# A change to a kernel

A Trainium2 kernel in raw Bass for eight cores. Each change is traced through the code before it is run; then its result is given, and at the end why.

## The inputs

From the reference program:

~~~python
kernel_name = 'mk_adj_preln_d2_adj_r2_8a7747'
~~~

The reference program's inputs, by name, type and shape, before any split over the cores:

~~~text
x: float32 [1354, 128]
adj: float32 [1354, 1354]
L0_gnn_weight: float32 [128, 128]
L0_gnn_bias: float32 [128]
L1_gnn_Wq: float32 [1024, 128]
L1_gnn_Wk: float32 [1024, 128]
L1_gnn_Wv: float32 [1024, 128]
L1_gnn_Wo: float32 [128, 1024]
~~~

## The kernel

This version passes the check below. Parts that the changes do not touch are left out, as marked.

~~~python
import struct
import concourse.bass as bass
from concourse import mybir
from contextlib import ExitStack
F32 = mybir.dt.float32
F16 = mybir.dt.float16
ALU = mybir.AluOpType
ACT = mybir.ActivationFunctionType
AX_X = mybir.AxisListType.X
N, D, H = 1354, 128, 8
P = 128
CORES = 8
C = D * H
HEADS = D // CORES
EXTRA = 96
TILES = -(-N // P)
# ... lines 17 to 19 left out
PADN = TILES * P
ROWPAD = TILES * ROWS
LEADROWS = 11
OUTROWS = 170
MINE = 182
HALF = MINE // 2
# ... lines 26 to 30 left out
Z = 4
ZW = D // Z
# ... lines 33 to 35 left out
MAX_NORM = 1.0 - 0.004
ARTANH_CLIP = 1.0 - 2.0 ** -23
ARTANH_MAX_NORM = 3.1063029
SCALE = float(D) ** -0.5
# ... lines 40 to 46 stand in the diff
ADDED_AT = EDGES[2] - ADDED
EXP_COLS = [(a, b - a) for a, b in zip(EDGES, EDGES[1:])]
SUMW = 339
SUM_COLS = [(c * SUMW, min(SUMW, N - c * SUMW)) for c in range(4)]
SLOTS = 3
LAST_BLOCK, EDGE = divmod(D + (HEADS - 1) * N, D)
LAST_COLS = [(max(0, g * SLOTS * D - EDGE), min(N, (g + 1) * SLOTS * D - EDGE)) for g in range(4)]
# ... lines 54 to 56 left out
VROW = H + 1
LEAD = 4
WARM_COLS = 4 * [BANK] + 5 * [2 * D] + 3 * [D] + 3 * [2 * D]
EXTRA_SUMS = ((0, 2), (2, 6), (6, TILES))
EXPS_AFTER = ((6,), (2, 5, 6))
# ... lines 62 to 68 stand in the diff
GROUPS = (0, P // 2)
SPLIT_ROWS = 4 * H
SCORE_ROWS = P // 2
MAX_ROWS = SCORE_ROWS - 1
# ... lines 73 to 75 left out
LAST_LAG = 2
QUIET = (HEADS - 1) * TILES - LEAD
OUT_ROWS = [HALF, LAST_BLOCK - HALF]
EARLY_ROWS = 64
# ... lines 80 to 90 stand in the diff
def stream_at(h):
    return LEADROWS * D + (h - 1) * N
def queries(h):
    return (0, N) if h else (N - EXTRA, EXTRA)
def order_of_maxima():
    order = [(h, s) for h in range(1, HEADS + 1) for s in range(TILES)]
# ... lines 97 to 101 left out
def parts_before(h):
    return len(EXTRA_TILES) + (h - 1) * 2 * TILES if h else 0
def lag_at(g):
    return max(LAST_LAG, LAG - max(0, g - QUIET + 1))
def sums_beside(h, i):
    g = (h - 1) * TILES + i
    return [(1 + n // TILES, n % TILES) for n in range(max(0, g - lag_at(g - 1)), g - lag_at(g) + 1)]
def sums_before(h):
    return 1 + (h - 1) * TILES if h else 0
def build_block(nc, x, x_mine, adj_t, adj_mine, w0_t, bias, carry, wqk, wv, wo, earlier, out):
    ctx = ExitStack()
    with ctx:
        def sb(name, shape, dt=F32):
# ... lines 115 to 117 left out
        def sem(name):
            return ctx.enter_context(nc.semaphore(name))
        q_split = nc.dram_tensor("q_split", (2 * H, STREAM), F16, kind="Internal").ap()
        k_split = nc.dram_tensor("k_split", (2 * H, STREAM), F16, kind="Internal").ap()
# ... lines 122 to 125 left out
        adj = adj_sb[:].rearrange("p (t n) -> p t n", t=TILES)
        ring = sb("ring", [P, TILES * N])
        probs = [ring[:, t * N:(t + 1) * N] for t in range(TILES)]
# ... lines 129 to 146 left out
        x_rows = sb("x_rows", [P, TILES, D])
# ... lines 148 to 164 left out
        block_t = sb("block_t", [P, Z, MINE])
        carry_sb = sb("carry_sb", [P, 2 * Z])
        v_stage = [sb(f"v_stage{k}", [P, D * VROW]) for k in range(2)]
        neg_adj_max = sb("neg_adj_max", [P, TILES])
        key_weight = sb("key_weight", [P, TILES])
        neg_row_top = sb("neg_row_top", [P, 1])
        neg_top = sb("neg_top", [P, 1])
# ... lines 172 to 178 stand in the diff
        wo_sb = sb("wo_sb", [P, H, D])
        earlier_sb = sb("earlier_sb", [P, 2])
        ident = sb("ident", [P, P])
        wpair_sb = sb("wpair_sb", [P, H, D // 2])
        diff = [sb(f"diff{b}", [P, LEAD_PAIRS]) for b in range(2)]
        q_ops = [sb(f"q_ops{b}", [P, PADN], F16) for b in range(3)]
        k_ops = [sb(f"k_ops{b}", [P, PADN], F16) for b in range(3)]
        pair_ops = [sb(f"pair_ops{b}", [P, LEAD_PAIRS], F16) for b in range(3)]
# ... lines 187 to 194 left out
        o_rows = [sb(f"o_rows{i}", [P, VROW, D]) for i in range(2)]
        recip_sum = sb("recip_sum", [P, 2, D])
        o_t = sb("o_t", [P, H, MINE])
        y_rows = mine_sup
        s_ps = ps("s_ps", [P, 4, BANK])
# ... lines 200 to 205 stand in the diff
        proj_bank = [t_ps[:, b, :] for b in range(3)] + [o_ps[:]] + [s_ps[:, b, :] for b in range(3)]
        dot_ps = o_ps[:, 0:TILES]
        adj_ps = s_ps[:, 3, :]
        x_loaded, w0_loaded, bias_loaded, w_loaded = sem("x_loaded"), sem("w0_loaded"), sem("bias_loaded"), sem("w_loaded")
        adj_loaded = [sem(f"adj_loaded{i}") for i in range(3)]
        adj_mine_loaded, mine_loaded, wo_loaded = sem("adj_mine_loaded"), sem("mine_loaded"), sem("wo_loaded")
        ident_set, pads_set, ones_set, o_pads_set = sem("ident_set"), sem("pads_set"), sem("ones_set"), sem("o_pads_set")
        stat_set, dve_step = sem("stat_set"), sem("dve_step")
        stat_ready, stat_done, scaled = sem("stat_ready"), sem("stat_done"), sem("scaled")
        rows_ready, rows_turned, rows_t_ready = sem("rows_ready"), sem("rows_turned"), sem("rows_t_ready")
        own_squared, mine_ready, mine_turned, kept_ready, blocks_ready = sem("own_squared"), sem("mine_ready"), sem("mine_turned"), sem("kept_ready"), sem("blocks_ready")
# ... lines 217 to 223 stand in the diff
        v_stored = [sem(f"v_stored{i}") for i in range(len(STORES))]
        ops_loaded = [sem(f"ops_loaded{b}") for b in range(3)]
        v_loaded = [sem(f"v_loaded{b}") for b in range(2)]
        neg_max_placed = [sem(f"neg_max_placed{b}") for b in range(2)]
        diff_ready, relu_ready = sem("diff_ready"), sem("relu_ready")
        singles_ready, singles_maxed = sem("singles_ready"), sem("singles_maxed")
        evens_ready, pairs_maxed = sem("evens_ready"), sem("pairs_maxed")
        neg_max_ready = sem("neg_max_ready")
        shifted_ready, exp_done = sem("shifted_ready"), sem("exp_done")
        first_ready, first_done = sem("first_ready"), sem("first_done")
# ... lines 234 to 240 stand in the diff
        PADS = 3 * 5 + 4
        def ops_of(h):
            return 8 * 16 * (h // 3 + 1)
# ... lines 244 to 247 left out
        def after_tile(h, i):
            ahead, s = h + 1 + (i + LEAD) // TILES, (i + LEAD) % TILES
            return (ahead, s) if ahead <= HEADS else None
        def pairs_of(m):
            return LEAD_PAIRS if m < len(FIRST_MAXIMA) else PAIRS
        def max_ps(m):
            first = m <= TILES
# ... lines 255 to 261 stand in the diff
        def tile_behind(h, i):
            g = (h - 1) * TILES + i + 1
            return (1 + g // TILES, g % TILES) if g < HEADS * TILES else None
        def pairs_beside(h, i):
            before = tile_before(h, i)
            return after_tile(*before) if before else FIRST_MAXIMA[-1]
        def quiet_before(h, i):
            return max(0, (h - 1) * TILES + i - QUIET)
        def placing(h, g):
            row = q_ops[h % 3][g + MAX_ROWS:g + SCORE_ROWS, :]
            return (row[:, 0:ROWS * TILES], neg_max[h % 2][0:ROWS, :]) if h else (row[:, 0:EXTRA], neg_max[0][0:EXTRA, 0:1])
        MAXIMA = order_of_maxima()
# ... lines 274 to 276 left out
        def _(sp):
            sp.dma_start(x_rows[:], x.rearrange("(p t) d -> p t d", t=TILES)).then_inc(x_loaded, 16)
            sp.dma_start(w0_sb[:, 0:D], w0_t).then_inc(w0_loaded, 16)
            sp.dma_start(bias_b[:], bias.to_broadcast([P, D])).then_inc(bias_loaded, 16)
            sp.dma_start(adj_mine_sb, adj_mine.rearrange("(p t) r -> p t r", t=TILES)).then_inc(adj_mine_loaded, 16)
            sp.dma_start(mine_x[0:HALF, :, :], x_mine.rearrange("(s p) d -> p s d", s=2)).then_inc(mine_loaded, 16)
            sp.dma_start(carry_sb[:], carry.to_broadcast([P, 2 * Z])).then_inc(mine_loaded, 16)
            sp.dma_start(wqk_sb, wqk.rearrange("p (w h j) -> p w h j", w=2, h=H)).then_inc(w_loaded, 16)
            sp.dma_start(wv_sb, wv).then_inc(w_loaded, 16)
            for i, (t0, t1) in enumerate(((0, 4), (4, 8), (8, TILES))):
                sp.dma_start(adj[:, t0:t1, :], adj_t.rearrange("(p t) n -> p t n", t=TILES)[:, t0:t1, :]).then_inc(adj_loaded[i], 16)
            sp.dma_start(wo_sb[:], wo.rearrange("p (h d) -> p h d", h=H)).then_inc(wo_loaded, 16)
            sp.dma_start(earlier_sb[:], earlier).then_inc(wo_loaded, 16)
            def load_keys(h, g):
                b, first = h % 3, stream_at(h)
                for r in (g, g + 2 * H):
                    sp.dma_start(k_ops[b][r:r + 2 * H, 0:N], k_split[:, first:first + N]).then_inc(ops_loaded[b], 16)
            def load_operands(h):
                b, first = h % 3, stream_at(h)
# ... lines 296 to 299 left out
                for g in GROUPS:
                    sp.dma_start(q_ops[b][g:g + SPLIT_ROWS, 0:n], q_src).then_inc(ops_loaded[b], 16)
# ... lines 302 to 306 left out
                for r in (0, 2 * H):
                    sp.dma_start(pair_ops[b][r:r + 2 * H, :], pair_split[:, first // 2:first // 2 + LEAD_PAIRS]).then_inc(ops_loaded[b], 16)
                load_keys(h, GROUPS[0])
            def load_v(h):
                b, first = h % 2, stream_at(h)
                src = v_rows[first:first + LASTROW, :].rearrange("(p t) c -> p (t c)", t=TILES)
                sp.dma_start(v_sb[b][0:FULL, :], src).then_inc(v_loaded[b], 16)
                sp.dma_start(v_sb[b][FULL:ROWS, 0:VROW], v_rows[first + LASTROW:first + N, :]).then_inc(v_loaded[b], 16)
# ... lines 315 to 358 left out
            for h in range(1, HEADS + 1):
                sp.wait_ge(shifted_ready, parts_before(h))
# ... lines 361 to 371 left out
                if h == HEADS - 2:
# ... lines 373 to 375 left out
                    sp.dma_start(o_rows[0][0:1, :, D - EXTRA:D], blocks[0:1, :, D - EXTRA:D]).then_inc(o_early, 16)
                    sp.dma_start(o_rows[0][1:HALF, :, :], blocks[1:HALF, :, :]).then_inc(o_early, 16)
                elif h == HEADS - 1:
                    for early in (HEADS - 3, HEADS - 2):
                        sp.wait_ge(sums_stored[early % 2], stored_of(early))
                    sp.dma_start(o_rows[1][0:LATE_BLOCK - HALF, :, :], blocks[HALF:LATE_BLOCK, :, :]).then_inc(o_loaded, 16)
                elif h == HEADS:
                    c0, w = SUM_COLS[3]
# ... lines 384 to 386 left out
                    sp.dma_start(o_rows[1][LATE_BLOCK - HALF:OUT_ROWS[1], :, :], blocks[LATE_BLOCK:LAST_BLOCK, :, :]).then_inc(o_loaded, 16)
            for n, (i, rows, _) in enumerate(Y_PARTS):
                first, last = (max(r, LEADROWS) if i == 0 else min(r, OUTROWS + LEADROWS - HALF) for r in (rows.start, rows.stop))
                at = i * HALF - LEADROWS
                sp.wait_ge(y_added, n + 1)
                sp.dma_start(out[at + first:at + last, :], y_rows[first:last, i, :]).then_inc(out_stored, 16)
            sp.wait_ge(out_stored, 16 * len(Y_PARTS))
        @block.gpsimd
        def _(pool):
            nc.gpsimd.memset(ident[:], 0.0).then_inc(ident_set, 1)
# ... lines 397 to 400 left out
            nc.gpsimd.memset(o_rows[0][:], 1.0).then_inc(o_pads_set, 1)
# ... lines 402 to 407 left out
            pads = [buf[:, N:PADN] for buf in k_ops] + [buf[:].bitcast(F32) for buf in q_ops + pair_ops] + [buf[:] for buf in v_sb + part_max]
            for part in pads:
                nc.gpsimd.memset(part, 0.0).then_inc(pads_set, 1)
            nc.gpsimd.memset(o_t[:], 0.0).then_inc(o_pads_set, 1)
            pool.wait_ge(xt_ready, len(ROW_BANKS))
            tt, ts = nc.gpsimd.tensor_tensor, nc.gpsimd.tensor_scalar
            A = slice(0, ROWS)
# ... lines 415 to 449 stand in the diff
            def weigh_v(h):
                pool.wait_ge(v_loaded[h % 2], 32 * (h // 2 + 1))
                rows = v_sb[h % 2][A, 0:TILES * VROW].rearrange("p (t c) -> p t c", c=VROW)
                tt(rows, rows, key_weight[A, :].unsqueeze(2).to_broadcast([ROWS, TILES, VROW]), ALU.mult).then_inc(v_weighted, 1)
            pool.wait_ge(key_weight_ready, 1)
            for h in range(2):
                weigh_v(h)
            for c, (t0, t1) in enumerate(EXTRA_TILES):
                pool.wait_ge(exp_done, c + 1)
                part = probs_extra[A, t0:t1, :]
                tt(part, part, adj[A, t0:t1, N - EXTRA:N], ALU.mult).then_inc(extra_probs, 1)
            for h in range(1, HEADS + 1):
# ... lines 462 to 468 stand in the diff
        M = slice(0, HALF)
        def st(name, n=TILES):
            return stat[A, at_stat[name], 0:n]
# ... lines 472 to 485 left out
        def _(act):
# ... lines 487 to 492 left out
            def load_table(func):
                act.wait_ge(ones_set, 3)
                if tables[0]:
                    act.wait_ge(table_loaded, tables[0])
                tables[0] += 1
# ... lines 498 to 504 stand in the diff
            exps = [0]
            def next_exp(parts=2):
                for _ in range(min(parts, 2 * TILES - exps[0])):
                    exp_part(exps[0] // 2, exps[0] % 2)
                    exps[0] += 1
            for b, t0, n in ROW_BANKS:
                act.wait_ge(rows_turned, b + 1)
                nc.scalar.activation(rows_t[:, t0:t0 + n, :], s_ps[:, b, 0:n * D].rearrange("p (t r) -> p t r", r=D)[:, :, 0:ROWS],
# ... lines 513 to 530 left out
            for i in range(n):
                nc.scalar.activation(xt[A, t0 + i, 0:D], t_ps[A, b, i * D:(i + 1) * D], ACT.Copy,
                                     scale=stat[A, at_stat["c1"], t0 + i:t0 + i + 1]).then_inc(xt_last, 1)
# ... lines 534 to 547 left out
            for z in range(1, Z):
                nc.scalar.activation(block_t[:, z, :].rearrange("p (s r) -> p s r", s=2),
                                     s_ps[:, 2, 0:2 * D].rearrange("p (s r) -> p s r", r=D)[:, :, 0:HALF], ACT.Relu,
                                     scale=carry_sb[:, Z + z:Z + z + 1]).then_inc(kept_ready, 1)
# ... lines 552 to 563 left out
            def relu_diff(h, s):
                m = TURN[h, s]
                act.wait_ge(diff_ready, m + 1)
                if m >= 2:
                    act.wait_ge(pairs_maxed, m - 1)
                nc.scalar.activation(diff[m % 2][:, 0:pairs_of(m)], max_ps(m)[0][0], ACT.Relu).then_inc(relu_ready, 1)
# ... lines 570 to 572 left out
                for c in range(7):
                    high_part(k, c)
                    if c in EXPS_AFTER[k]:
                        next_exp()
# ... lines 577 to 583 stand in the diff
                for i in range(2):
                    for p in range(2):
                        if LOW_AT[i][p] == k:
                            copy_turned(i, p)
            for u, (h, s) in enumerate(FIRST_MAXIMA):
                relu_diff(h, s)
                next_exp(2 if u < 2 else 1)
                if u == TILES + 2:
                    act.wait_ge(neg_top_ready, 1)
                    act.wait_ge(adj_max_ready, TILES)
                    nc.scalar.activation(key_weight[A, :], neg_adj_max[A, :], ACT.Exp, bias=neg_top[A], scale=-2.0).then_inc(key_weight_ready, 1)
                    for c, (t0, t1) in enumerate(EXTRA_TILES):
                        act.wait_ge(shifted_ready, c + 1)
                        nc.scalar.activation(probs_extra[A, t0:t1, :], t_ps[A, c, 0:(t1 - t0) * EXTRA].rearrange("p (t u) -> p t u", u=EXTRA),
                                             ACT.Exp, scale=SCALE).then_inc(exp_done, 1)
            for h in range(1, HEADS + 1):
                for i in range(TILES):
                    if h >= 2:
                        act.wait_ge(tile_summed, sums_before(h - 1) + i + 1)
                    elif i == TILES - 1:
                        act.wait_ge(tile_summed, 1)
                    if (h, i) == (1, LATE_TILE):
# ... lines 606 to 620 stand in the diff
                    copy_turned_at((h - 1) * TILES + i - QUIET)
            copy_turned_at(LAST_QUIET)
            act.wait_ge(tile_summed, sums_before(HEADS + 1))
# ... lines 624 to 626 left out
        def _(dve):
# ... lines 628 to 638 left out
            tt, ts, stt = nc.vector.tensor_tensor, nc.vector.tensor_scalar, nc.vector.scalar_tensor_tensor
            recip = nc.vector.reciprocal
# ... lines 641 to 647 left out
            for b, t0, n in ROW_BANKS:
                stt(out=centred[A, t0:t0 + n, :], in0=st("mean2")[:, t0:t0 + n].unsqueeze(2).to_broadcast([ROWS, n, D]), scalar=-0.5,
                    in1=x_rows[A, t0:t0 + n, :], op0=ALU.mult, op1=ALU.add).then_inc(rows_ready, 1)
# ... lines 651 to 731 left out
            for b, t0, n in ROW_BANKS[:-1]:
                tt(xt[A, t0:t0 + n, 0:D], t_ps[A, b, 0:n * D].rearrange("p (t d) -> p t d", d=D),
                   st("c1")[:, t0:t0 + n].unsqueeze(2).to_broadcast([ROWS, n, D]), ALU.mult).then_inc(xt_ready, 1)
            def adj_maximum(t):
                dve.wait_ge(adj_loaded[t // 4], 16)
                nc.vector.tensor_reduce(neg_adj_max[A, t:t + 1], adj[A, t, :], AX_X, ALU.max, negate=True).then_inc(adj_max_ready, 1)
# ... lines 738 to 747 left out
            for s in range(2):
                stt(out=mine_sup[M, s, :], in0=bias_b[M, :], scalar=own("w")[:, s:s + 1], in1=s_ps[M, s, 0:D],
                    op0=ALU.mult, op1=ALU.add).then_inc(sup_ready, 1)
# ... lines 751 to 780 left out
            for s in range(2):
                ts(mine_h[M, s, :], mine_x[M, s, :], own_mv[M, s, 0:1], own("r")[:, s:s + 1], ALU.subtract, ALU.mult).then_inc(mine_ready, 1)
            dve.wait_ge(mine_turned, 1)
            ts(block_t[:, 0, :].rearrange("p (s r) -> p s r", s=2),
               s_ps[:, 0, 0:2 * D].rearrange("p (s r) -> p s r", r=D)[:, :, 0:HALF], 0.0, None, ALU.max).then_inc(blocks_ready, 1)
            dve.wait_ge(blocks_ready, 1)
            for z in range(1, Z):
                dve.wait_ge(kept_ready, z)
                stt(out=block_t[:, z, 0:MINE - 1], in0=block_t[:, 0, 1:MINE], scalar=carry_sb[:, z:z + 1],
                    in1=block_t[:, z, 0:MINE - 1], op0=ALU.mult, op1=ALU.add).then_inc(blocks_ready, 1)
            def low_part(k, c):
                n = BLOCKS[k][1]
                dve.wait_ge(high_done, 7 * k + c + 1)
                part = stage[k][c // 2]
                tt(part[0:n, low_rows(c), :], bank_of(k, c)[0:n, :].rearrange("p (h j) -> p h j", j=D if c < 4 else D // 2),
                   part[0:n, high_rows(c), :], ALU.subtract).then_inc(low_done, 1)
# ... lines 797 to 802 left out
            def single_maximum(h, s):
                m = TURN[h, s]
                dve.wait_ge(singles_ready, m + 1)
                nc.vector.reduce_max(part_max[h % 2][:, s, 1:2], max_ps(m)[0][2], AX_X).then_inc(singles_maxed, 1)
            def pair_maximum(h, s):
                m = TURN[h, s]
                dve.wait_ge(evens_ready, m + 1)
                dve.wait_ge(relu_ready, m + 1)
                d = diff[m % 2][:, 0:pairs_of(m)]
                nc.vector.tensor_tensor_reduce(out=d, in0=max_ps(m)[0][1], in1=d, scale=1.0, scalar=LOWEST, op0=ALU.add, op1=ALU.max,
                                               accum_out=part_max[h % 2][:, s, 0:1]).then_inc(pairs_maxed, 1)
            def join_parts(h):
                b, n = h % 2, max_tiles(h)
                dve.wait_ge(singles_maxed, TURN[h, n - 1] + 1)
                dve.wait_ge(pairs_maxed, TURN[h, n - 1] + 1)
                if h >= 2:
                    dve.wait_ge(neg_max_placed[b], placed_of(h - 2))
# ... lines 820 to 827 stand in the diff
                tt(probs[t][A, c0:c0 + w], third_ps[(h * TILES + t) % 2][A, 0:w], adj[A, t, c0:c0 + w], ALU.mult).then_inc(vec_probs, 1)
            def copy_sums(h):
                dve.wait_ge(tile_summed, sums_before(h + 1))
                if h >= 1:
# ... lines 832 to 845 stand in the diff
                stt(out=o_t[:, heads, at:at + n], in0=turn_ps[:, heads, 0:n], scalar=earlier_sb[:, 0:1], in1=o_t[:, heads, at:at + n],
                    op0=ALU.mult, op1=ALU.add).then_inc(o_t_high, 1)
            def copy_turned_at(k):
                for i in range(2):
                    for p in range(2):
                        if HIGH_AT[i][p] == k:
                            copy_turned(i, p)
            def add_residual(n):
                dve.wait_ge(y_ready, n + 1)
                i, rows, y = Y_PARTS[n]
                tt(y_rows[rows, i, :], mine_x[rows, i, :], y[rows, :], ALU.add).then_inc(y_added, 1)
            for u, (h, s) in enumerate(FIRST_MAXIMA[:1 + TILES]):
# ... lines 858 to 860 left out
                if u == 1:
                    dve.wait_ge(adj_max_ready, TILES)
                    nc.vector.tensor_reduce(neg_row_top[A], neg_adj_max[A], AX_X, ALU.min).then_inc(row_top_ready, 1)
# ... lines 864 to 868 left out
                elif u == 8:
                    dve.wait_ge(top_spread, 1)
                    ts(neg_top[:], adj_ps[:, P:P + 1], 2.0, None, ALU.mult).then_inc(neg_top_ready, 1)
# ... lines 872 to 880 left out
            for h in range(1, HEADS + 1):
                for i in range(TILES):
                    ahead, pairs, before = after_tile(h, i), pairs_beside(h, i), tile_before(h, i)
                    if before:
                        third_product(*before)
                    if i == (LAG if h < HEADS else LAST_LAG) - 1:
                        copy_sums(h - 1)
                    if ahead:
                        single_maximum(*ahead)
                    if pairs:
# ... lines 891 to 904 stand in the diff
            add_residual(0)
            dve.wait_ge(last_turned, 1)
            turned = t_ps[:, 0, 0:SLOTS * P].rearrange("p (k g c) -> p c g k", k=SLOTS, g=4)
            link(ts(last_sum[:], turned[:, H, :, :], LEAST_SUM, None, ALU.max))
            link(recip(last_sum[:], last_sum[:]))
            at = LEADROWS + LAST_BLOCK
            link(tt(last_normed[:].rearrange("p h (g k) -> p h g k", k=SLOTS), turned[:, 0:H, :, :],
                    last_sum[:].unsqueeze(1).to_broadcast([P, H, 4, SLOTS]), ALU.mult))
            link(ts(o_t[:, :, at:at + 4 * SLOTS], last_normed[:], earlier_sb[:, 1:2], None, ALU.mult))
            part = o_t[:, :, at - 1:at - 1 + 4 * SLOTS]
            stt(out=part, in0=last_normed[:], scalar=earlier_sb[:, 0:1], in1=part, op0=ALU.mult, op1=ALU.add).then_inc(last_placed, 1)
# ... lines 916 to 918 left out
        def _(pe):
            mm = nc.tensor.matmul
# ... lines 921 to 965 left out
            pe.wait_ge(wpair_ready, 1)
            def project(k, c, z):
                r0, n = BLOCKS[k]
                bank = bank_of(k, c)[0:n, :]
                if c < 5:
                    width = D if c < 4 else D // 2
                    cols = slice(z * width // Z, (z + 1) * width // Z)
# ... lines 973 to 976 left out
            pe.wait_ge(blocks_ready, 1)
            for c in range(2):
                project(0, c, 0)
            for c in range(5):
                for z in range(1 if c < 2 else 0, Z):
                    if c == 0:
                        pe.wait_ge(blocks_ready, z + 1)
# ... lines 984 to 992 left out
            def max_queries(h, s, g):
                rows = slice(g, g + MAX_ROWS)
                return q_ops[h % 3][rows, s::TILES] if h else q_ops[0][rows, 0:P]
            def diff_scores(h, s):
# ... lines 997 to 1000 left out
                if m >= ago:
                    pe.wait_ge(relu_ready, m - ago + 1)
# ... lines 1003 to 1005 left out
                mm(diff_ps, max_queries(h, s, GROUPS[0]), pair_ops[h % 3][0:MAX_ROWS, 0:pairs_of(m)], start=True, stop=True).then_inc(diff_ready, 1)
            def single_scores(h, s):
                m = TURN[h, s]
                (_, _, single_ps), ago = max_ps(m)
                if m >= ago:
                    pe.wait_ge(singles_maxed, m - ago + 1)
                g = GROUPS[1]
                mm(single_ps, max_queries(h, s, g), k_ops[h % 3][g:g + MAX_ROWS, 2 * pairs_of(m):N], start=True, stop=True).then_inc(singles_ready, 1)
            def even_scores(h, s):
                m = TURN[h, s]
                (_, even_ps, _), ago = max_ps(m)
                if m >= ago:
                    pe.wait_ge(pairs_maxed, m - ago + 1)
                g = GROUPS[1]
                mm(even_ps, max_queries(h, s, g), k_ops[h % 3][g:g + MAX_ROWS, 0:2 * pairs_of(m):2], start=True, stop=True).then_inc(evens_ready, 1)
            def shifted_third(h, t, c):
                b = h % 2
# ... lines 1023 to 1030 stand in the diff
                    pe.wait_ge(vec_probs, weighed_before(h) + t - 1)
                c0, w = EXP_COLS[c]
# ... lines 1033 to 1040 stand in the diff
            def add_adjacency(h, t):
                if h == 1:
                    pe.wait_ge(ident_half_set, 1)
                    pe.wait_ge(adj_split, t + 1)
                c0, w = EXP_COLS[1]
                for part in range(2):
                    ins = mm(t_ps[:, 1, ADDED_AT - c0:w], ident_half[0:ROWS, :], adj_halves[0:ROWS, t, part * ADDED:(part + 1) * ADDED],
                             start=False, stop=part == 1)
                ins.then_inc(shifted_ready, 1)
            def weighted_sum(h, t):
                b = h % 2
                if t == 0:
# ... lines 1053 to 1060 stand in the diff
                    ins = mm(o_ps[32 * c:32 * c + VROW, at:at + w], v_sb[b][0:ROWS, t * VROW:(t + 1) * VROW],
                             probs[t][0:ROWS, c0:c0 + w], start=t == 0, stop=t == TILES - 1)
                ins.then_inc(tile_summed, 1)
            def extra_scores():
                pe.wait_ge(relu_ready, 1 + TILES)
                pe.wait_ge(singles_maxed, 1 + TILES)
                pe.wait_ge(pairs_maxed, 1 + TILES)
# ... lines 1068 to 1070 left out
                for c, (t0, t1) in enumerate(EXTRA_TILES):
                    for t in range(t0, t1):
                        ins = mm(t_ps[:, c, (t - t0) * EXTRA:(t - t0 + 1) * EXTRA], k_ops[0][0:SCORE_ROWS, t::TILES], q_ops[0][0:SCORE_ROWS, 0:EXTRA],
                                 start=True, stop=True)
                    ins.then_inc(shifted_ready, 1)
            def extra_sum(k):
                if k == 0:
                    pe.wait_ge(v_weighted, 1)
                t0, t1 = EXTRA_SUMS[k]
                pe.wait_ge(extra_probs, 1 + max(c for c, (first, _) in enumerate(EXTRA_TILES) if first < t1))
                for t in range(t0, t1):
                    ins = mm(o_ps[0:VROW, 0:EXTRA], v_sb[0][0:ROWS, t * VROW:(t + 1) * VROW], probs_extra[0:ROWS, t, :],
# ... lines 1083 to 1100 stand in the diff
                    weigh_output(0, [head for head in range(H) if WEIGH_AT[head] == k])
            def weigh_output(n, heads):
                i, rows, y = Y_PARTS[n]
                pe.wait_ge(wo_loaded, 32)
                pe.wait_ge(o_t_low, 2 * i + 1 + heads[-1] // TURN_HEADS)
                pe.wait_ge(o_t_high, 2 * i + 1 + heads[-1] // TURN_HEADS)
                for h in heads:
                    ins = mm(y[rows, :], o_t[:, h, i * HALF + rows.start:i * HALF + rows.stop], wo_sb[:, h, :], start=h == 0, stop=h == H - 1)
                if h == H - 1:
                    ins.then_inc(y_ready, 1)
            pe.wait_ge(pads_set, PADS)
            for u, (h, s) in enumerate(FIRST_MAXIMA):
                diff_scores(h, s)
                single_scores(h, s)
                if u == len(FIRST_MAXIMA) - 1:
                    shifted_third(1, 0, 0)
# ... lines 1117 to 1123 left out
                if u == 3:
                    pe.wait_ge(row_top_ready, 1)
                    nc.tensor.transpose(adj_ps[0:1, 0:ROWS], neg_row_top[0:ROWS, :], ident[0:ROWS, 0:ROWS]).then_inc(top_turned, 1)
                elif u == 6:
                    pe.wait_ge(ones_set, 3)
                    pe.wait_ge(top_found, 1)
                    mm(adj_ps[:, P:P + 1], ones_row[:], top_one[:], start=True, stop=True).then_inc(top_spread, 1)
# ... lines 1131 to 1140 stand in the diff
                        diff_scores(*ahead)
                        single_scores(*ahead)
                    shifted_third(h, i, 2)
                    if pairs:
                        even_scores(*pairs)
# ... lines 1146 to 1152 stand in the diff
                    finish_sums(LAST_QUIET)
            pe.wait_ge(edge_placed, 16)
            mm(o_ps[0:VROW, 0:EDGE], ident[0:VROW, 0:VROW], o_edge[:], start=True, stop=True).then_inc(edge_added, 1)
            pe.wait_ge(exp_done, parts_before(HEADS + 1))
            weigh_output(1, range(0, TURN_HEADS))
            pe.wait_ge(sums_copied, HEADS + 1)
            for k in range(SLOTS):
                ins = nc.tensor.transpose(t_ps[:, 0, k * P:(k + 1) * P], o_last[:, k * P:(k + 1) * P], ident[:])
# ... lines 1161 to 1164 left out
def kernel(x, adj, L0_gnn_weight, L0_gnn_bias, L1_gnn_Wq, L1_gnn_Wk, L1_gnn_Wv, L1_gnn_Wo):
# ... lines 1166 to 1168 left out
    x, adj = np.asarray(x), np.asarray(adj)
# ... lines 1170 to 1203 left out
~~~

## The check

Each version is built for the chip and then run in the instruction-level simulator with its race detector on. The run must end, and the outputs must be finite and agree with the reference within bounds. A version can fail by a data race, a semaphore race, a deadlock, NaN or inf, wrong values, a read of memory that it has not written, or a refusal by the build. The simulator fills memory that was never written with NaN and refuses most reads of bytes that still belong to an earlier tile.

## Change 1, to the kernel above

~~~diff
--- before.py
+++ after.py
@@ -40,7 +40,6 @@
 BANK = 512
 PAIRS = 422
 LEAD_PAIRS = BANK
-POOLW_LAST = 420
 EDGES = (0, BANK, N - BANK, N)
 ADDED = 120
 LOWEST_ADDED = -60000.0
@@ -62,7 +61,6 @@
 MAXIMA_AFTER = ((4, 4), (1, 3, 4))
 EARLY_MAXIMA = 3
 EARLY_HALVES = 3
-EARLY_SHIFTS = -(-EARLY_HALVES // 2)
 EXTRA_TURN = 4
 LATE_TILE = 3
 V_TURN = 9
@@ -80,11 +78,10 @@
 NORM_HEADS = 2
 NORMS = H // NORM_HEADS
 LAST_QUIET = HEADS * TILES - QUIET
-RECIP_AT = (0, 9)
-NORM_AT = (1, 10)
-TURN_AT = (3, 12)
-LOW_AT = ((5, 7), (13, LAST_QUIET))
-HIGH_AT = ((6, 8), (14, LAST_QUIET))
+DIVISORS_AT = (1, 9)
+TURN_AT = (2, 10)
+LOW_AT = ((4, 6), (12, 14))
+HIGH_AT = ((5, 7), (13, LAST_QUIET))
 WEIGH_AT = (10, 11, 12, 13, 14, 14, LAST_QUIET, LAST_QUIET)
 TURN_HEADS = H // 2
 LATE_BLOCK = (D + (HEADS - 2) * N) // D
@@ -172,7 +169,7 @@
         top_one = sb("top_one", [1, 1])
         ident_half = sb("ident_half", [P, P], F16)
         adj_score = [sb(f"adj_score{b}", [P, ADDED]) for b in range(2)]
-        adj_halves = adj[:, :, ADDED_AT:EDGES[2]].bitcast(F16)
+        adj_halves = x_rows[:].rearrange("p t d -> p (t d)")[:, 0:TILES * ADDED].bitcast(F16).rearrange("p (t a) -> p t a", a=2 * ADDED)
         adj_shift = sb("adj_shift", [P, TILES])
         table_scratch = sb("table_scratch", [1, 1])
         ones_row = sb("ones_row", [1, P])
@@ -200,6 +197,7 @@
         t_ps = ps("t_ps", [P, 3, BANK])
         o_ps = ps("o_ps", [P, BANK])
         turn_ps = s_ps[:, 0:2, :].rearrange("p b (h r) -> p (b h) r", r=D)
+        divisor_ps = s_ps[:, 2, D:2 * D]
         Y_PARTS = [(0, slice(0, HALF), s_ps[:, 2, 0:D]), (1, slice(0, EARLY_ROWS), t_ps[:, 1, 0:D]), (1, slice(EARLY_ROWS, HALF), s_ps[:, 3, 0:D])]
         pair_ps = t_ps[:, 0:2, :].rearrange("p b c -> p (b c)")
         third_ps = [t_ps[:, 2, :], s_ps[:, 3, :]]
@@ -217,7 +215,7 @@
         w0_ready, mx_ready, mx_squared, dots_ready = sem("w0_ready"), sem("mx_ready"), sem("mx_squared"), sem("dots_ready")
         xt_ready, xt_last, sup_ready, support_ready = sem("xt_ready"), sem("xt_last"), sem("sup_ready"), sem("support_ready")
         adj_max_ready, top_turned, top_found, top_spread, adj_shift_ready = sem("adj_max_ready"), sem("top_turned"), sem("top_found"), sem("top_spread"), sem("adj_shift_ready")
-        row_top_ready, neg_top_ready, v_weighted, key_weight_ready, ident_half_set, adj_scored, adj_high, adj_split, wpair_ready, table_loaded = sem("row_top_ready"), sem("neg_top_ready"), sem("v_weighted"), sem("key_weight_ready"), sem("ident_half_set"), sem("adj_scored"), sem("adj_high"), sem("adj_split"), sem("wpair_ready"), sem("table_loaded")
+        row_top_ready, neg_top_ready, v_weighted, key_weight_ready, ident_half_set, adj_scored, adj_clipped, adj_high, adj_split, wpair_ready, table_loaded = sem("row_top_ready"), sem("neg_top_ready"), sem("v_weighted"), sem("key_weight_ready"), sem("ident_half_set"), sem("adj_scored"), sem("adj_clipped"), sem("adj_high"), sem("adj_split"), sem("wpair_ready"), sem("table_loaded")
         e_ready = sem("e_ready")
         proj_done, high_done, low_done = sem("proj_done"), sem("high_done"), sem("low_done")
         qk_stored = [[sem(f"qk_stored{i}_{w}") for w in range(3)] for i in range(len(STORES))]
@@ -234,7 +232,7 @@
         vec_probs, side_probs, pool_probs, extra_probs = sem("vec_probs"), sem("side_probs"), sem("pool_probs"), sem("extra_probs")
         tile_summed, sums_copied = sem("tile_summed"), sem("sums_copied")
         sums_stored = [sem(f"sums_stored{b}") for b in range(2)]
-        o_early, o_loaded, recip_ready, normed = sem("o_early"), sem("o_loaded"), sem("recip_ready"), sem("normed")
+        o_early, o_loaded, divisors_turned, recip_ready, normed = sem("o_early"), sem("o_loaded"), sem("divisors_turned"), sem("recip_ready"), sem("normed")
         edge_placed, edge_added, last_turned, last_placed = sem("edge_placed"), sem("edge_added"), sem("last_turned"), sem("last_placed")
         o_turned, o_t_low, o_t_high, y_ready, y_added, out_stored = sem("o_turned"), sem("o_t_low"), sem("o_t_high"), sem("y_ready"), sem("y_added"), sem("out_stored")
         block = ctx.enter_context(nc.Block())
@@ -255,7 +253,7 @@
             n, a = pairs_of(m), t_ps if first and m % 2 else s_ps
             return (a[:, 0, 0:n], a[:, 1, 0:n], a[:, 2, 0:N - 2 * n]), 2 if first or m == TILES + 1 else 1
         def pool_queries(h, i):
-            return POOLW_LAST if (h, i) == (HEADS, TILES - 1) else ADDED_AT
+            return ADDED_AT if after_tile(h, i) else EDGES[1]
         def tile_before(h, i):
             g = (h - 1) * TILES + i - 1
             return (1 + g // TILES, g % TILES) if g >= 0 else None
@@ -415,35 +413,40 @@
             def shift_adj(t):
                 pool.wait_ge(adj_max_ready, t + 1)
                 ts(adj_shift[A, t:t + 1], neg_adj_max[A, t:t + 1], 2.0, 1.0, ALU.mult, ALU.mult).then_inc(adj_shift_ready, 1)
-            for t in range(EARLY_SHIFTS):
-                shift_adj(t)
-            pool.wait_ge(adj_shift_ready, EARLY_SHIFTS)
+            def score_adj(t):
+                pool.wait_ge(adj_loaded[t // 4], 16)
+                pool.wait_ge(adj_shift_ready, t + 1)
+                if t >= 2:
+                    pool.wait_ge(adj_split, t - 1)
+                ts(adj_score[t % 2][A, :], adj[A, t, ADDED_AT:EDGES[2]], neg_adj_max[A, t:t + 1], 2.0 / SCALE, ALU.add, ALU.mult).then_inc(adj_scored, 1)
+            def split_adj(t):
+                score, high, low = adj_score[t % 2][A, :], adj_halves[A, t, 0:ADDED], adj_halves[A, t, ADDED:2 * ADDED]
+                pool.wait_ge(adj_scored, t + 1)
+                ts(score, score, 0.0, LOWEST_ADDED, ALU.min, ALU.max).then_inc(adj_clipped, 1)
+                pool.wait_ge(adj_clipped, t + 1)
+                ts(high, score, 1.0, 1.0, ALU.mult, ALU.mult).then_inc(adj_high, 1)
+                pool.wait_ge(adj_high, t + 1)
+                tt(low, score, high, ALU.subtract).then_inc(adj_split, 1)
+            shift_adj(0)
+            score_adj(0)
+            shift_adj(1)
             pool.wait_ge(w_loaded, 32)
             nc.gpsimd.tensor_tensor(wpair_sb[:], wqk_sb[:, 1, :, 1::2], wqk_sb[:, 1, :, 0::2], ALU.subtract).then_inc(wpair_ready, 1)
             pool.wait_ge(wpair_ready, 1)
+            score_adj(1)
+            pool.wait_ge(adj_scored, 2)
             for i, g in enumerate(GROUPS):
                 pool.wait_ge(pads_set, len(pads) + 3 * i)
                 for buf in k_ops:
                     nc.gpsimd.memset(buf[g + SPLIT_ROWS:g + 2 * SPLIT_ROWS, 0:N].bitcast(F32), TWO_ONES).then_inc(pads_set, 1)
             pool.wait_ge(pads_set, PADS)
             ts(ident_half[:], ident[:], 1.0, 1.0, ALU.mult, ALU.mult).then_inc(ident_half_set, 1)
-            def split_adj(t):
-                pool.wait_ge(adj_loaded[t // 4], 16)
-                score, high, low = adj_score[t % 2][A, :], adj_halves[A, t, 0:ADDED], adj_halves[A, t, ADDED:2 * ADDED]
-                ts(score, adj[A, t, ADDED_AT:EDGES[2]], neg_adj_max[A, t:t + 1], 2.0 / SCALE, ALU.add, ALU.mult).then_inc(adj_scored, 1)
-                pool.wait_ge(adj_scored, 2 * t + 1)
-                ts(score, score, 0.0, LOWEST_ADDED, ALU.min, ALU.max).then_inc(adj_scored, 1)
-                pool.wait_ge(adj_scored, 2 * t + 2)
-                ts(high, score, 1.0, 1.0, ALU.mult, ALU.mult).then_inc(adj_high, 1)
-                pool.wait_ge(adj_high, t + 1)
-                tt(low, score, high, ALU.subtract).then_inc(adj_split, 1)
-            for t in range(EARLY_SHIFTS, TILES):
+            pool.wait_ge(blocks_ready, Z)
+            for t in range(2):
+                split_adj(t)
+            for t in range(2, TILES):
                 shift_adj(t)
-                if t == EARLY_MAXIMA:
-                    pool.wait_ge(blocks_ready, Z)
-                if t >= EARLY_MAXIMA:
-                    split_adj(t - EARLY_MAXIMA)
-            for t in range(TILES - EARLY_MAXIMA, TILES):
+                score_adj(t)
                 split_adj(t)
             pool.wait_ge(adj_split, TILES)
             pool.wait_ge(e_ready, TILES)
@@ -462,7 +465,10 @@
                 for t in range(TILES):
                     if t == V_TURN and h < HEADS:
                         weigh_v(h + 1)
-                    pool.wait_ge(exp_done, parts_before(h) + 2 * t + 1)
+                    if after_tile(h, t):
+                        pool.wait_ge(exp_done, parts_before(h) + 2 * t + 1)
+                    else:
+                        pool.wait_ge(first_done, quiet_before(h, t) + 1)
                     cols = slice(0, pool_queries(h, t))
                     tt(probs[t][A, cols], probs[t][A, cols], adj[A, t, cols], ALU.mult).then_inc(pool_probs, 1)
         A = slice(0, ROWS)
@@ -498,7 +504,9 @@
                 nc.scalar.activation(table_scratch[:], ones_row[0:1, 0:1], func).then_inc(table_loaded, 1)
             def exp_part(t, part):
                 act.wait_ge(adj_shift_ready, t + 1)
-                cols = (slice(0, ADDED_AT), slice(EDGES[2], N))[part]
+                if part:
+                    act.wait_ge(adj_scored, t + 1)
+                cols = (slice(0, ADDED_AT), slice(ADDED_AT, N))[part]
                 ins = nc.scalar.activation(adj[A, t, cols], adj[A, t, cols], ACT.Exp, bias=adj_shift[A, t:t + 1], scale=2.0)
                 if part:
                     ins.then_inc(e_ready, 1)
@@ -577,7 +585,7 @@
             def copy_turned(i, p):
                 act.wait_ge(o_pads_set, 2)
                 act.wait_ge(wo_loaded, 32)
-                act.wait_ge(o_turned, 2 * i + p + 1)
+                act.wait_ge(normed, NORMS * i + 2 * (p + 1))
                 n, at, heads = OUT_ROWS[i], LEADROWS + i * HALF, slice(TURN_HEADS * p, TURN_HEADS * (p + 1))
                 nc.scalar.activation(o_t[:, heads, at:at + n], turn_ps[:, heads, 0:n], ACT.Copy, scale=earlier_sb[:, 1:2]).then_inc(o_t_low, 1)
             def copy_turned_at(k):
@@ -606,15 +614,16 @@
                         for stored in qk_stored:
                             for w in range(3):
                                 act.wait_ge(stored[w], 16)
-                    first = 0
-                    if not after_tile(h, i):
-                        first = EDGES[1]
+                    if after_tile(h, i):
+                        act.wait_ge(shifted_ready, parts_before(h) + 2 * i + 1)
+                        nc.scalar.activation(probs[i][A, 0:EDGES[2]], pair_ps[A, 0:EDGES[2]], ACT.Exp, scale=SCALE).then_inc(exp_done, 1)
+                        relu_diff(*after_tile(h, i))
+                    else:
                         act.wait_ge(first_ready, quiet_before(h, i) + 1)
-                        nc.scalar.activation(probs[i][A, 0:first], pair_ps[A, 0:first], ACT.Exp, scale=SCALE).then_inc(first_done, 1)
-                    act.wait_ge(shifted_ready, parts_before(h) + 2 * i + 1)
-                    nc.scalar.activation(probs[i][A, first:EDGES[2]], pair_ps[A, first:EDGES[2]], ACT.Exp, scale=SCALE).then_inc(exp_done, 1)
-                    if after_tile(h, i):
-                        relu_diff(*after_tile(h, i))
+                        nc.scalar.activation(probs[i][A, 0:EDGES[1]], pair_ps[A, 0:EDGES[1]], ACT.Exp, scale=SCALE).then_inc(first_done, 1)
+                        second = pair_ps[A, EDGES[1]:EDGES[2]]
+                        act.wait_ge(shifted_ready, parts_before(h) + 2 * i + 1)
+                        nc.scalar.activation(second, second, ACT.Exp, scale=SCALE).then_inc(exp_done, 1)
                     act.wait_ge(shifted_ready, parts_before(h) + 2 * i + 2)
                     third = third_ps[(h * TILES + i) % 2][A, 0:EXP_COLS[2][1]]
                     nc.scalar.activation(third, third, ACT.Exp, scale=SCALE).then_inc(exp_done, 1)
@@ -820,8 +829,8 @@
                 nc.vector.tensor_reduce(neg_max[b][:, 0:n], part_max[b][:, 0:n, :], AX_X, ALU.max, negate=True).then_inc(neg_max_ready, 1)
             def side_product(h, t):
                 dve.wait_ge(exp_done, parts_before(h) + 2 * t + 1)
-                cols = slice(POOLW_LAST, ADDED_AT)
-                tt(probs[t][A, cols], probs[t][A, cols], adj[A, t, cols], ALU.mult).then_inc(side_probs, 1)
+                cols = slice(EDGES[1], EDGES[2])
+                tt(probs[t][A, cols], pair_ps[A, cols], adj[A, t, cols], ALU.mult).then_inc(side_probs, 1)
             def third_product(h, t):
                 dve.wait_ge(exp_done, parts_before(h) + 2 * (t + 1))
                 c0, w = EXP_COLS[2]
@@ -832,14 +841,15 @@
                     dve.wait_ge(sums_stored[(h - 1) % 2], stored_of(h - 1))
                 nc.vector.tensor_copy(o_sb[:], o_ps[:, 0:SUMW]).then_inc(sums_copied, 1)
             def recip_sums(i):
-                dve.wait_ge(o_loaded if i else o_early, 32)
+                dve.wait_ge(divisors_turned, i + 1)
                 n = OUT_ROWS[i]
-                recip(recip_sum[0:n, i, :], o_rows[i][0:n, H, :]).then_inc(recip_ready, 1)
+                recip(recip_sum[:, i, 0:n], divisor_ps[:, 0:n]).then_inc(recip_ready, 1)
             def normalise(i, p):
                 dve.wait_ge(recip_ready, i + 1)
+                dve.wait_ge(o_turned, NORMS * i + p + 1)
                 n = OUT_ROWS[i]
-                part = o_rows[i][0:n, NORM_HEADS * p:NORM_HEADS * (p + 1), :]
-                tt(part, part, recip_sum[0:n, i, :].unsqueeze(1).to_broadcast([n, NORM_HEADS, D]), ALU.mult).then_inc(normed, 1)
+                part = turn_ps[:, NORM_HEADS * p:NORM_HEADS * (p + 1), 0:n]
+                tt(part, part, recip_sum[:, i, 0:n].unsqueeze(1).to_broadcast([P, NORM_HEADS, n]), ALU.mult).then_inc(normed, 1)
             def copy_turned(i, p):
                 dve.wait_ge(o_t_low, 2 * i + p + 1)
                 n, at, heads = OUT_ROWS[i], LEADROWS + i * HALF - 1, slice(TURN_HEADS * p, TURN_HEADS * (p + 1))
@@ -891,14 +901,14 @@
                         pair_maximum(*pairs)
                         if pairs[1] == TILES - 1:
                             join_parts(pairs[0])
-                    if (h, i) == (HEADS, TILES - 1):
+                    if not ahead:
                         side_product(h, i)
                     k = (h - 1) * TILES + i - QUIET
                     for half in range(2):
-                        if k == RECIP_AT[half]:
+                        if k == DIVISORS_AT[half]:
                             recip_sums(half)
-                        if 0 <= k - NORM_AT[half] < NORMS:
-                            normalise(half, k - NORM_AT[half])
+                        if 0 <= k - TURN_AT[half] < NORMS:
+                            normalise(half, k - TURN_AT[half])
                     copy_turned_at(k)
             third_product(HEADS, TILES - 1)
             copy_turned_at(LAST_QUIET)
@@ -1023,8 +1033,8 @@
                 if t == 0 and c == 0:
                     pe.wait_ge(neg_max_placed[b], placed_of(h))
                 quiet, before = after_tile(h, t) is None, tile_before(h, t)
-                if c == 0 and before and after_tile(*before) is None:
-                    pe.wait_ge(first_done, quiet_before(h, t))
+                if c < 2 and quiet_before(h, t):
+                    pe.wait_ge((first_done, side_probs)[c], quiet_before(h, t))
                 elif c == 0 or c == 1 and quiet:
                     pe.wait_ge(exp_done, parts_before(h) + 2 * t - 1 if before else len(EXTRA_TILES))
                 elif c == 2 and (h > 1 or t >= 2):
@@ -1033,8 +1043,8 @@
                 bank = third_ps[(h * TILES + t) % 2] if c == 2 else t_ps[:, c, :]
                 g = GROUPS[c == 1 or c == 2 and quiet]
                 rows = slice(g, g + SCORE_ROWS)
-                ins = mm(bank[:, 0:w], k_ops[h % 3][rows, t::TILES], q_ops[h % 3][rows, c0:c0 + w], start=True, stop=c != 1)
-                if c == 2:
+                ins = mm(bank[:, 0:w], k_ops[h % 3][rows, t::TILES], q_ops[h % 3][rows, c0:c0 + w], start=True, stop=c != 1 or quiet)
+                if c == 2 or c == 1 and quiet:
                     ins.then_inc(shifted_ready, 1)
                 elif c == 0 and quiet:
                     ins.then_inc(first_ready, 1)
@@ -1053,8 +1063,8 @@
                     pe.wait_ge(v_weighted, h + 1)
                     pe.wait_ge(sums_copied, h)
                 pe.wait_ge(vec_probs, weighed_before(h) + t + 1)
-                if (h, t) == (HEADS, TILES - 1):
-                    pe.wait_ge(side_probs, 1)
+                if after_tile(h, t) is None:
+                    pe.wait_ge(side_probs, quiet_before(h, t) + 1)
                 pe.wait_ge(pool_probs, (h - 1) * TILES + t + 1)
                 cols = [(c0, w, 0) for c0, w in SUM_COLS] if h < HEADS else [(c0, c1 - c0, 0 if c0 else EDGE) for c0, c1 in LAST_COLS]
                 for c, (c0, w, at) in enumerate(cols):
@@ -1083,18 +1093,29 @@
                              start=t == 0, stop=t == TILES - 1)
                 if t1 == TILES:
                     ins.then_inc(tile_summed, 1)
+            def turn_divisors(i):
+                pe.wait_ge(o_loaded if i else o_early, 32)
+                if i:
+                    pe.wait_ge(recip_ready, i)
+                else:
+                    pe.wait_ge(singles_maxed, len(MAXIMA))
+                n = OUT_ROWS[i]
+                nc.tensor.transpose(divisor_ps[:, 0:n], o_rows[i][0:n, H, :], ident[0:n, 0:n]).then_inc(divisors_turned, 1)
             def turn_sums(i, p):
-                pe.wait_ge(normed, NORMS * i + p + 1)
                 if i:
                     pe.wait_ge(o_t_low, 2 * i)
                     pe.wait_ge(o_t_high, 2 * i)
-                n, heads = OUT_ROWS[i], range(NORM_HEADS * p, NORM_HEADS * (p + 1))
-                for h in heads:
+                else:
+                    pe.wait_ge(relu_ready, len(MAXIMA))
+                    pe.wait_ge(pairs_maxed, len(MAXIMA))
+                n = OUT_ROWS[i]
+                for h in range(NORM_HEADS * p, NORM_HEADS * (p + 1)):
                     ins = nc.tensor.transpose(turn_ps[:, h, 0:n], o_rows[i][0:n, h, :], ident[0:n, 0:n])
-                if heads.stop % TURN_HEADS == 0:
-                    ins.then_inc(o_turned, 1)
+                ins.then_inc(o_turned, 1)
             def finish_sums(k):
                 for half in range(2):
+                    if k == DIVISORS_AT[half]:
+                        turn_divisors(half)
                     if 0 <= k - TURN_AT[half] < NORMS:
                         turn_sums(half, k - TURN_AT[half])
                 if k in WEIGH_AT:
@@ -1131,10 +1152,13 @@
             for h in range(1, HEADS + 1):
                 for i in range(TILES):
                     ahead, pairs = after_tile(h, i), pairs_beside(h, i)
-                    add_adjacency(h, i)
-                    finish_sums((h - 1) * TILES + i - QUIET)
+                    if ahead:
+                        add_adjacency(h, i)
                     for tile in sums_beside(h, i):
                         weighted_sum(*tile)
+                    if not ahead:
+                        shifted_third(h, i, 1)
+                    finish_sums((h - 1) * TILES + i - QUIET)
                     if h == 1 and 1 <= i <= len(EXTRA_SUMS):
                         extra_sum(i - 1)
                     if ahead:
@@ -1146,7 +1170,8 @@
                     following = tile_behind(h, i)
                     if following:
                         shifted_third(*following, 0)
-                        shifted_third(*following, 1)
+                        if after_tile(*following):
+                            shifted_third(*following, 1)
             for t in range(TILES - LAST_LAG, TILES):
                 weighted_sum(HEADS, t)
                 if t == TILES - 2:
~~~

### Trace

1. Hunks in order.
- Constants: `POOLW_LAST` and `EARLY_SHIFTS` go. The schedule becomes `DIVISORS_AT=(1,9)`, `TURN_AT=(2,10)`, with new `LOW_AT` and `HIGH_AT`.
- `adj_halves` moves from `adj` columns 722:842 into `x_rows`.
- `divisor_ps = s_ps[:, 2, D:2 * D]` is new. So are the semaphores `adj_clipped` and `divisors_turned`.
- `pool_queries` gives 722, or 512 on tiles with no `after_tile`.
- Pool: `score_adj` is split from `split_adj`. The product on a quiet tile waits `first_done`.
- ACT: `exp_part` part 1 covers 722:1354. `copy_turned` waits `normed`. Quiet tiles exponentiate `pair_ps` 512:842 in place.
- DVE: `side_product` reads `pair_ps`, `recip_sums` reads `divisor_ps`, `normalise` works in place in `turn_ps`.
- PE: quiet tiles skip `add_adjacency`, `shifted_third(h,i,1)` moves, and `turn_divisors` and new waits appear. `turn_sums` no longer waits `normed`.

2. Numbers. TILES=11, HEADS=16, EDGES=(0,512,842,1354), ADDED_AT=722. With g=(h-1)*11+i and QUIET=161, the quiet tiles are g=161..175, that is k=0..14, and LAST_QUIET=15. `divmod(20438,128)` gives LAST_BLOCK=159, EDGE=86, OUT_ROWS=[91,68]. NORMS=4.

3. Does the new home of `adj_halves` fit? 11*120=1320 floats of 1408, read as 11 by 240 F16, fits. The first write is in `split_adj(0)`, after `pool.wait_ge(blocks_ready, Z)`. The printed reader, DVE's `centred` instruction, is far earlier on the queue that raises `blocks_ready` to 1+3=4. Any other reader or alias of `x_rows` is in left-out lines and cannot be judged.

4. Is the raw adjacency read before Exp overwrites it? `score_adj(t)` reads 722:842 and increments `adj_scored` once. `exp_part(t,1)` waits `adj_scored, t + 1`. Two score buffers: t=2 waits `adj_split` 1, t=10 waits 9, so each slot is free. Clip, high and low are chained by `adj_scored`, `adj_clipped` and `adj_high`. Closed.

5. Can this chain deadlock with ACT? `exp_part(2,1)` comes after `high_part(0,6)` and needs Pool past `blocks_ready` 4. That needs the ACT `kept_ready` increments, which stand before the `high_part` loop. Tile 3 needs `adj_max_ready` 4, and DVE's printed constants place two maxima after `low_part(0,4)`, already fed. No cycle.

6. Do the counts agree? On a non-quiet tile, `shifted_ready` rises in `add_adjacency` and at c=2. On a quiet tile it rises at c=1 and c=2. `exp_done` still rises twice. Tile 161 has its c=0 issued by iteration 160 and c=1 by iteration 161. Its c=1 wait is `exp_done` for tile 160, covering the read of both banks. Tile 162 waits `first_done` 1 and `side_probs` 1. Tile 175 waits 14 and 14. Each matches the last reader of its bank.

7. Is the side product legal and ordered? One input is PSUM, the other SBUF, both from partition 0, and the output is SBUF. ACT waited `tile_summed` before the exps, so DVE's write of `probs` 512:842 inherits that order through `exp_done`. `weighted_sum` waits `side_probs, quiet_before(h, t) + 1`, up to 15. Later `weigh_output(1, ...)` writes `t_ps` bank 1 and follows that wait on PE. Closed.

8. Do copies of sums block? `copy_sums(15)` at DVE g=166 needs `weighted_sum` of g=164, which PE issues no later than g=166, before c=1 of that tile. It needs nothing later from DVE. Closed.

9. Are the divisors right? `o_rows[i][0:n, H, :]` transposed is [128, n], with n=91 then 68. `recip_sum[:, i, 0:n]` matches, and all 128 partitions are written. The first transpose follows `singles_maxed, len(MAXIMA)`, which frees bank 2. The multiplication is by divisors of the same row and column, so values agree.

10. Who shares a bank in `turn_ps`? It is `s_ps` banks 0 and 1, four 128-column heads each. `turn_sums(0,p)` writes heads 2p and 2p+1, so p=0,1 share bank 0 and p=2,3 share bank 1. `normalise(0,p)` reads and writes the same pairs. Question: at k=3 PE writes heads 2,3 of bank 0. Is DVE's `normalise(0,0)` on heads 0,1, issued at k=2, finished?

11. Follow g=164 (k=3) on PE. `turn_sums(0,1)` waits `relu_ready` and `pairs_maxed` at `len(MAXIMA)`, met since g=161. Before it, `shifted_third(...,1)` waits `side_probs` 3, raised by `side_product` of g=163. On DVE in g=163 the order is `third_product`, `side_product`, then `normalise(0,0)`. So the increment PE consumes stands just before the normalisation. The `weighted_sum` ahead is for g=162 or earlier, whose `vec_probs` is raised no later than the start of DVE's g=163. The c=0 wait is on ACT's `first_done`, which does not wait for `normed` until `copy_turned(0,0)` at k=4. Nothing orders the two.

12. Do disjoint columns excuse it? No. The Trainium skill's PSUM page says a TensorE write and a VectorE read or write in the same bank and quadrant collide even at different addresses, and raise an error. Both span all 128 partitions. The removed `pe.wait_ge(normed, ...)` belonged to an arrangement where DVE worked in SBUF, and `o_turned` rose once per bank of four heads. The timing is close as well: the normalisation starts right behind `side_product`, while PE needs only one 330-column matmul first.

13. Other places of the kind. `turn_sums(0,3)` at k=5 against `normalise(0,2)` in bank 1 repeats it, and half 1 does too at k=11 and k=13. Also `recip_sums(1)` at k=9 reads bank 2, while `weigh_output(0,[0])` at k=10 writes bank 2 columns 0:128. Its waits are `wo_loaded`, `o_t_low` 1 and `o_t_high` 1; the nearest DVE wait is `side_probs` 10, again raised before the reciprocal. Unordered.

14. The ACT copies: `copy_turned(0,0)` waits `normed` 2, while DVE and PE by then work in bank 1. DVE's high copy waits `o_t_low`. For i=1, `turn_sums` waits `o_t_high` 2. Closed.

15. Weighing. Values, counts and progress close on the printed lines. What remains is unordered sharing of a PSUM bank by PE and DVE, met first at g=164 between `turn_sums(0,1)` and `normalise(0,0)`. The forecast is a bank-conflict race there; the doubt is whether the detector judges by bank or only by bytes.

Verdict before the run: it fails with a data race (chance of passing: 36 in 100).

### Result

The version failed with a data race.

~~~text
PsumBankConflict: PSUM bank conflict (core 0): PE WRITE(s_ps) and the earlier DVE WRITE(s_ps) both use PSUM bank 0, partitions 0-31, and nothing orders them: the earlier instruction is DVE instruction #886 and engine PE is only synchronized with DVE instructions through #885.
Prior Instruction I-4221 : DVE TensorTensor wait:S[o_turned]>=1 out=[dt.float32@s_ps_set:[[2048, 128], [128, 2], [1, 91]]] in=[dt.float32@s_ps_set:[[2048, 128], [128, 2], [1, 91]], dt.float32@recip_sum_set:[[256, 128], [0, 2], [1, 91]]] op=AluOpType.mult  update:S[normed]++1
Current Instruction I-7821 :  PE Matmult wait:S[pairs_maxed]>=177 out=[dt.float32@s_ps_set+256:[[2048, 128], [1, 91]]] in=[dt.float32@ident_set:[[128, 91], [1, 91]], dt.float32@o_rows0_set+256:[[1152, 91], [1, 128]]] start_tensor_calc=True stop_tensor_calc=True is_transpose=True tile_size=(128, 128) tile_position=(0, 0) 
~~~

## Trying a fix

Steps 10 to 12 found it: DVE #886 is `normalise(0,0)` (`o_turned` 1), and I-7821 is head 2 of `turn_sums(0,1)`, ordered only through #885, `side_product`. Each bank's second turn needs `normed`. Step 13's bank 2 slip needs `recip_ready` 2 before `weigh_output`.

~~~diff
--- before.py
+++ after.py
@@ -1103,4 +1103,6 @@
                 nc.tensor.transpose(divisor_ps[:, 0:n], o_rows[i][0:n, H, :], ident[0:n, 0:n]).then_inc(divisors_turned, 1)
             def turn_sums(i, p):
+                if NORM_HEADS * p % TURN_HEADS:
+                    pe.wait_ge(normed, NORMS * i + p)
                 if i:
                     pe.wait_ge(o_t_low, 2 * i)
@@ -1122,4 +1124,5 @@
                     weigh_output(0, [head for head in range(H) if WEIGH_AT[head] == k])
             def weigh_output(n, heads):
+                pe.wait_ge(recip_ready, 2)
                 i, rows, y = Y_PARTS[n]
                 pe.wait_ge(wo_loaded, 32)
~~~

For p=1 and p=3 the waits ask for `normed` 1, 3, 5 and 7, each raised one DVE iteration earlier by the normalisation in that bank. `recip_ready` 2 comes from k=9, before the first weighing at k=10. None needs a later PE instruction, so no cycle shows in the printed lines. The main risk is a second fault behind the first, in the new adjacency path or left-out lines. Chance of passing: 84 in 100.

The patched version passed the check.

The run confirms that waiting for `normed` 1, 3, 5 and 7 and `recip_ready` 2 leaves the simulator nothing to report; it was not run on a chip. The two hunks were not run apart, so neither is proven alone. The patch cures the fault. It gives up the overlap of a bank's second pair of transposes with DVE's first normalisation there, and the overlap of the first weighing with `recip_sums(1)`; these are the overlaps that the bank rule forbids. The `recip_ready` wait in later `weigh_output` calls is already met. The printed code shows no further place to mend.

## Why change 1 failed

The deciding rule is the Trainium skill's PSUM page: two engines that access one bank and quadrant at the same time collide even at disjoint columns. Before the change DVE normalised in `o_rows`, in SBUF, and `pe.wait_ge(normed, NORMS * i + p + 1)` held PE's transposes behind it; the change moved the product into `turn_ps` and dropped that wait.

On a chip, an overlap in time would raise `PSUM_COLLISION` and could drop most of the DVE write (not run).

The trace in hindsight. Steps 10 and 11 decided it, and they hold: the message shows the pair they name. The doubt in step 15, whether the detector judges by bank or by bytes, is settled: it judges by bank and partitions. The second fault in step 13, `recip_sums(1)` against `weigh_output(0,[0])`, and the repeats at p=3 and in half 1 were not reported by the failing run; the patched version orders them all. Step 3 rested partly on left-out lines about `x_rows`, and the pass of the patched version, which keeps that placement, agrees with it in the simulator.

To carry over. When a DVE step that reads or writes PSUM moves into a bank that PE fills in several pieces, check that each later PE write to that bank and quadrant is ordered after the end of that step, even if the columns are disjoint. The step's own increment, or one ordered after it, gives that order; an increment raised by the instruction just before it does not.
